# A change to a kernel

A Trainium2 kernel in Tile. Each change is traced through the code before it is run; then its result is given, and at the end why.

## The inputs

From the reference program:

~~~python
kernel_name = 'mk_seq_postln_d4_jaxref_r8_78e143'
~~~

The reference program's inputs, by name, type and shape:

~~~text
L0_attn_x: float32 [1, 1024, 256]
L0_attn_Wq: float32 [256, 2048]
L0_attn_Wk: float32 [256, 512]
L0_attn_Wv: float32 [256, 512]
L0_attn_Wo: float32 [2048, 256]
L0_attn_lam: float32 [16]
L0_ffn_Wr: float32 [256, 8]
L0_ffn_Wg: float32 [8, 256, 256]
L0_ffn_Wu: float32 [8, 256, 256]
L0_ffn_Wd: float32 [8, 256, 256]
L1_attn_Wq: float32 [256, 2048]
L1_attn_bq: float32 [2048]
L1_attn_Wk: float32 [256, 2048]
L1_attn_bk: float32 [2048]
L1_attn_Wv: float32 [256, 2048]
L1_attn_bv: float32 [2048]
L1_attn_Wo: float32 [2048, 256]
L1_attn_bo: float32 [256]
L1_ffn_w_gate_up: float32 [2048, 256]
L1_ffn_w_proj: float32 [256, 1024]
L2_attn_W_qkv: float32 [768, 256]
L2_attn_W_proj: float32 [256, 256]
L2_ffn_gate_W_packed: int32 [2048, 128]
L2_ffn_gate_scales: float32 [2048, 8]
L2_ffn_up_W_packed: int32 [2048, 128]
L2_ffn_up_scales: float32 [2048, 8]
L2_ffn_down_W_packed: int32 [256, 1024]
L2_ffn_down_scales: float32 [256, 64]
L3_attn_Wq: float32 [2048, 256]
L3_attn_Wk: float32 [512, 256]
L3_attn_Wv: float32 [512, 256]
L3_attn_Wo: float32 [256, 2048]
L3_attn_q_scale: float32 [128]
L3_attn_k_scale: float32 [128]
L3_ffn_router_w: float32 [64, 256]
L3_ffn_gate_up_proj: float32 [64, 128, 256]
L3_ffn_down_proj: float32 [64, 256, 64]
L3_ffn_shared_gate_w: float32 [64, 256]
L3_ffn_shared_up_w: float32 [64, 256]
L3_ffn_shared_down_w: float32 [256, 64]
L3_ffn_shared_expert_gate_w: float32 [1, 256]
~~~

## The kernel

This version passes the check below. Parts that the changes do not touch are left out, as marked.

~~~python
import math
from contextlib import ExitStack, contextmanager
import ml_dtypes
import numpy as np
import concourse.bass as bass
import concourse.tile as tile
from concourse import mybir
from concourse._compat import with_exitstack
from concourse.masks import make_causal_mask, make_identity
F32 = mybir.dt.float32
F32R = mybir.dt.float32r
BF16 = mybir.dt.bfloat16
# ... lines 13 to 17 left out
P = 128
T = 1024
NT = T // P
D = 256
NC = D // P
HALF = 512
PAD = 64
NEG = -1e30
LN_EPS = 1e-5
class Kit:
# ... lines 28 to 42 left out
    def scope(self, wide=2, **sizes):
        with ExitStack() as ctx:
            for n, b in sizes.items():
                self.pools[n] = ctx.enter_context(
                    self.tc.tile_pool(name=f"{n}_{self.count}", bufs=b, reuse_waits="tile")
# ... lines 48 to 58 left out
    def tile(self, pool, shape, dtype=F32, tag=None, bufs=None):
        self.count += 1
        tag = tag or pool
        return self.pools[pool].tile(
            list(shape), dtype, tag=tag, name=f"{tag}_{self.count}", bufs=bufs
        )
    def wide(self):
        return self.tile("wide", [P, 2 * HALF])
    def bank(self):
        return self.tile("bank", [P, HALF])
# ... lines 69 to 76 left out
    def constants(self):
# ... lines 78 to 99 left out
        self.xT = self.tile("state", [P, NC, PAD + T], tag="xT")
# ... lines 101 to 106 left out
        return self.tc.manual_schedule(engines={e.PE, e.Activation, e.DVE, e.Pool})
    def xcols(self, c, lo, n):
        return self.xT[:, c, PAD + lo : PAD + lo + n]
    def project(self, out, weight, lo, n):
        for c in range(NC):
            self.nc.tensor.matmul(
                out, lhsT=weight(c), rhs=self.xcols(c, lo, n), start=c == 0, stop=c == NC - 1
            )
    def project_rows(self, out, weight, lo, n=P):
        for c in range(NC):
            self.nc.tensor.matmul(
                out, lhsT=self.xcols(c, lo, n), rhs=weight(c), start=c == 0, stop=c == NC - 1
            )
    def transpose_two(self, t, split=False, parts=None):
        ps = self.bank()
        for c in range(NC):
            for i in range(2):
                at = (c * 2 + i) * P
                cols = slice(c, D, 2) if split else slice(c * P, (c + 1) * P)
# ... lines 126 to 128 left out
        ps = ps.rearrange("p (c n) -> p c n", c=NC)
# ... lines 130 to 133 left out
    def split2(self, x, high, low):
        self.nc.scalar.copy(high, x)
        self.nc.vector.tensor_tensor(low, x, high.bitcast(F32), ALU.subtract)
    def layernorm(self):
        for half in range(2):
# ... lines 139 to 141 left out
        tiles = range(4 * half, 4 * half + 4)
# ... lines 143 to 160 left out
    def exp_scores(self, scores, n, scale=None):
# ... lines 162 to 166 left out
        top, total, low = (st[:, i : i + 1] for i in range(3))
# ... lines 168 to 201 left out
    def ffn(self, chunks, count, hidden, beside=iter(())):
# ... lines 203 to 218 left out
    def add_ffn(self, acc, scale=None):
        nc = self.nc
        yT = [self.tile("p4", [P, T]) for _ in range(NC)]
        for half in range(2):
            cols = slice(half * HALF, (half + 1) * HALF)
# ... lines 224 to 242 left out
        for half in range(2):
# ... lines 244 to 259 left out
    def selector(self, n):
        t = self.tile("st", [3 * n, n], BF16, tag=f"select{n}", bufs=1)
        for i in range(3):
            cols = self.ident[: 3 * n, i * n : (i + 1) * n]
# ... lines 264 to 268 left out
class Pipe:
    def __init__(self, k):
        self.k, self.first, self.second, self.rest, self.queued = k, None, None, [], []
    def unit(self, query, key, blocks, pts, slot, scale=None):
# ... lines 273 to 275 left out
    def advance(self, new=None):
# ... lines 277 to 283 left out
        if self.second:
            probs, n, _, pts_, slot_ = self.second
            k.transpose_probs(probs, n // P, pts_, slot_)
        self.second = self.first
        self.first = None
# ... lines 289 to 300 left out
def window_masks(k):
# ... lines 302 to 304 left out
    for h in range(2):
        rows = slice(h * 64, h * 64 + 64)
        nc.gpsimd.memset(mask, 0.0)
        for first in range(2):
# ... lines 309 to 319 left out
    k.same = k.tile("mask", [P, P], BF16, tag="same")
    for h in (0, 64):
        rows = slice(h, h + 64)
# ... lines 323 to 326 left out
def attn0(k, a):
# ... lines 328 to 330 left out
    wk, wq, wo = [None] * 2, [None] * 4, [None] * 4
    def load_keys(i):
        wk[i] = k.weights(
            [P, NC, 512],
            a["L0_attn_Wk"][:, i * 512 : (i + 1) * 512].rearrange("(c p) f -> p c f", p=P),
        )
    def load(g):
        cols = slice(g * 512, (g + 1) * 512)
        wq[g] = k.weights(
            [P, NC, 512], a["L0_attn_Wq"][:, cols].rearrange("(c p) f -> p c f", p=P)
        )
# ... lines 342 to 348 left out
    wv = k.weights([P, NC, 512], a["L0_attn_Wv"].rearrange("(c p) f -> p c f", p=P))
    lam = k.tile("rope", [P, 4, 2], tag="lam", bufs=1)
    for pair in range(2):
# ... lines 352 to 359 left out
    def rotated(weight, half, first, second, scale):
        parts = []
# ... lines 362 to 378 left out
    keys, queries = {}, {}
    def operands(g, half):
        if half == 0:
            keys[g] = [k.tile("k", [P, PAD + T]) for _ in range(2)]
            for kt in keys[g]:
                nc.gpsimd.memset(kt[:, :PAD], 0.0)
        cols = slice(PAD + half * HALF, PAD + (half + 1) * HALF)
        yield from rotated(
            lambda i, c: wk[g // 2][:, c, (g % 2 * 2 + i) * P : (g % 2 * 2 + i + 1) * P],
            half, *(kt[:, cols].rearrange("p (b n) -> p b n", n=64) for kt in keys[g]), 0.125,
        )
        queries[g, half] = [k.tile("q", [P, 8, 2, 64]) for _ in range(2)]
        for pair in range(2):
            yield from rotated(
                lambda i, c: wq[g][:, c, (2 * pair + i) * P : (2 * pair + i + 1) * P],
                half, *(q[:, :, pair, :] for q in queries[g, half]), 1.0,
            )
    odd, even = [], []
    def make_values(t):
        vt = k.tile("v", [P, 512])
        ps = k.bank()
        k.project_rows(ps, lambda c: wv[:, c, :], t * P)
        nc.scalar.copy(vt, ps)
        odd.append(vt)
        vt = k.tile("v", [P, 512])
        if t == 0:
            nc.gpsimd.memset(vt[:64], 0.0)
        else:
            nc.sync.dma_start(out=vt[:64], in_=odd[t - 1][64:])
        nc.sync.dma_start(out=vt[64:], in_=odd[t][:64])
        even.append(vt)
    runs = [(g, half) for g in range(4) for half in range(2)]
    with k.in_order():
        for _ in operands(*runs[0]):
            pass
        units = [(g, t) for g in range(4) for t in range(NT)]
        ahead, made = iter(()), {}
        for i in range(len(units) + 3):
            ending = iter(())
            if i >= 3:
                g, t = units[i - 3]
                ending = attn0_values(k, t, g, made.pop(i - 3), (even, odd), wo[g])
            next(ending, None)
            if i - 1 in made:
                next(made[i - 1])
            if i < len(units):
                g, t = units[i]
                if t % 4 == 0:
                    for _ in ahead:
                        pass
                    at = i // 4 + 1
                    ahead = operands(*runs[at]) if at < len(runs) else iter(())
                    if t == 0 and 0 < g < 3:
                        load(g + 1)
                next(ahead, None)
                if g == 0:
                    make_values(t)
            next(ending, None)
            if i < len(units):
                made[i] = attn0_probs(k, t, g, queries[g, t // 4], keys[g], lam)
                next(made[i])
                if i % 2:
                    next(ahead, None)
            if i - 1 in made:
                made[i - 1] = next(made[i - 1])
            for _ in ending:
                pass
def attn0_probs(k, t, g, queries, keys, lam):
    nc = k.nc
    sc = k.wide()
    for r in range(2):
        rows = slice(r * 64, r * 64 + 64)
        mask = k.near_first if t == 0 else k.near
        nc.tensor.matmul(
            sc[:, r * HALF : (r + 1) * HALF].rearrange("p (f b n) -> p f b n", f=2, b=2),
            lhsT=k.same[rows], rhs=mask[rows].unsqueeze(1).to_broadcast([64, 2, 2, P]),
# ... lines 455 to 457 left out
    for f in range(2):
        for b in range(2):
            for r in range(2):
                rows = slice(r * 64, r * 64 + 64)
                nc.tensor.matmul(
                    sc[:, r, f, b, :],
                    lhsT=queries[f][rows, t % 4 * 2 + b].rearrange("p a n -> p (a n)"),
                    rhs=keys[f][rows, t * P + b * 64 : t * P + b * 64 + P],
# ... lines 466 to 473 left out
    for r in range(2):
        for f in range(2):
            for b in range(2):
                at = r * 4 + f * 2 + b
                nc.scalar.activation(
                    e[:, r, f, b, :], sc[:, r, f, b, :], AF.Exp, bias=top[:, at : at + 1],
                    accum_out=total[:, at : at + 1],
                )
    yield
    by = total.rearrange("p (r f b) -> p r f b", r=2, f=2)
# ... lines 484 to 490 left out
    for r in range(2):
        for b in range(2):
            nc.vector.scalar_tensor_tensor(
                diff[:, r, b, :], e[:, r, 1, b, :], factor[:, r, b : b + 1], e[:, r, 0, b, :],
                ALU.mult, ALU.add,
# ... lines 496 to 500 left out
    nc.vector.scalar_tensor_tensor(norm, by[:, :, 0, :], 1e-6, sums, ALU.mult, ALU.add)
# ... lines 502 to 506 left out
def attn0_values(k, t, g, four, values, wo):
    nc = k.nc
    ps = k.bank()
    for i in range(4):
        nc.tensor.transpose(ps[:, i * P : (i + 1) * P], four[:, i, :], k.ident)
    pt = k.tile("pt", [P, 2, 2, P])
    nc.scalar.copy(pt.rearrange("p r b n -> p (r b n)"), ps)
    yield
    out = k.bank()
    for b in range(2):
        nc.tensor.matmul(
            out[:, b * 256 : (b + 1) * 256].rearrange("p (r n) -> p r n", r=2),
            lhsT=values[b][t][:, g * P : (g + 1) * P], rhs=pt[:, :, b, :],
            start=True, stop=True,
        )
    oT = k.tile("ot", [P, 4, 2, 64])
    nc.scalar.copy(
# ... lines 524 to 540 left out
def ffn0(k, a):
    nc = k.nc
    blocks = 2 * T // P + 7
    gu = k.tile("gu", [P, 8, NC, 512])
    wd = k.tile("wd", [P, 8, NC, D])
    rows = k.tile("dram", [T, D], tag="moe_rows")
# ... lines 547 to 549 left out
    for tile_ in ternary_tiles[:2]:
        next(tile_)
    for half in range(2):
        nc.sync.dma_start(
            out=rows[half * HALF : (half + 1) * HALF, :].rearrange("(t p) d -> p t d", p=P),
            in_=k.x[:, 4 * half : 4 * half + 4, :],
        )
    for e in range(8):
        for i, n in enumerate(("L0_ffn_Wg", "L0_ffn_Wu")):
            nc.sync.dma_start(
                out=gu[:, e, :, i * D : (i + 1) * D], in_=a[n][e].rearrange("(c p) f -> p c f", p=P)
            )
        nc.sync.dma_start(out=wd[:, e], in_=a["L0_ffn_Wd"][e].rearrange("(c p) h -> p c h", p=P))
    def small(shape, dtype=F32):
        return k.tile("route", shape, dtype)
    before, all_ones = (k.tile("route", [P, P], BF16, tag=n, bufs=1) for n in ("before", "ones"))
# ... lines 566 to 570 left out
    count = k.tile("route", [P, P], I32, tag="count", bufs=1)
    nc.gpsimd.iota(count, pattern=[[1, P]], base=0, channel_multiplier=0)
    cols = k.tile("route", [P, P], tag="cols", bufs=1)
    nc.gpsimd.tensor_copy(cols, count)
    part = k.tile("route", [P, 1], I32, tag="part", bufs=1)
    nc.gpsimd.iota(part, pattern=[[1, 1]], base=0, channel_multiplier=1)
    place = k.tile("route", [P, 1], tag="place", bufs=1)
    nc.gpsimd.tensor_copy(place, part)
    ps = k.bank()[:, : NT * 8].rearrange("p (t e) -> p t e", t=NT)
    for t in range(NT):
        k.project_rows(ps[:, t, :], lambda c: wr[:, c, :], t * P)
# ... lines 582 to 587 left out
    chosen, mine = small([P, 2, NT]), k.tile("route", [P, 2, NT, 8], tag="mine", bufs=1)
    for i in range(2):
        nc.vector.tensor_copy(chosen[:, i, :], which[:, :, i])
    nc.vector.tensor_tensor(
        mine, cols[:, :8].unsqueeze(1).unsqueeze(1).to_broadcast([P, 2, NT, 8]),
# ... lines 593 to 596 left out
    nc.vector.tensor_tensor(taken[:, :NT, :], mine[:, 0], mine[:, 1], ALU.add)
# ... lines 598 to 608 left out
    nc.vector.tensor_scalar(number, rank[:, NT, :], 127.0, None, ALU.add)
    nc.vector.tensor_scalar(number, number, 7, None, ALU.logical_shift_right)
    sums = [small([P, 16]) for _ in range(4)]
# ... lines 612 to 614 left out
    for i, by in enumerate((1, 2, 4)):
        nc.vector.tensor_tensor(
            sums[i + 1][:, 8:], sums[i][:, 8:], sums[i][:, 8 - by : 16 - by], ALU.add
        )
    ends, starts = sums[3][:, 8:], sums[3][:, 7:15]
    at = k.tile("route", [P, NT, 8], tag="at", bufs=1)
    nc.vector.scalar_tensor_tensor(
        at, starts.unsqueeze(1).to_broadcast([P, NT, 8]), float(P), rank[:, :NT, :],
        ALU.mult, ALU.add,
    )
    nc.vector.tensor_tensor(
        mine, mine, at.unsqueeze(1).to_broadcast([P, 2, NT, 8]), ALU.mult
    )
    slot = small([P, 2 * NT])
    nc.vector.tensor_reduce(slot, mine.rearrange("p k t e -> p (k t) e"), axis=AX.X, op=ALU.add)
    slots = k.tile("route", [P, 2 * NT], I32, tag="slots", bufs=1)
# ... lines 631 to 634 left out
    is_column = k.tile("route", [P, 2 * NT, P], BF16, tag="is_column", bufs=1)
    is_block = k.tile("route", [P, 2, NT, 2, blocks], BF16, tag="is_block", bufs=1)
    nc.vector.tensor_tensor(
        is_column, cols.unsqueeze(1).to_broadcast([P, 2 * NT, P]),
        column.unsqueeze(2).to_broadcast([P, 2 * NT, P]), ALU.is_equal,
    )
    hit = k.tile("route", [P, 2, NT, blocks], tag="hit", bufs=1)
    nc.vector.tensor_tensor(
        hit.rearrange("p k t b -> p (k t) b"),
        cols[:, :blocks].unsqueeze(1).to_broadcast([P, 2 * NT, blocks]),
        block.unsqueeze(2).to_broadcast([P, 2 * NT, blocks]), ALU.is_equal,
    )
    nc.vector.tensor_scalar(is_block[:, :, :, 0, :], hit, place, None, ALU.mult)
    for i in range(2):
        nc.vector.tensor_tensor(
            is_block[:, i, :, 1, :], hit[:, i],
            cols[:, :NT].unsqueeze(2).to_broadcast([P, NT, blocks]), ALU.mult,
        )
    ps = k.bank()[:, : 2 * blocks].rearrange("p (i b) -> p i b", i=2)
# ... lines 654 to 658 left out
    low = small([P, blocks])
    nc.vector.tensor_copy(low, ps[:, 0, :])
    tokens = k.tile("route", [P, blocks], I32, tag="tokens", bufs=1)
    nc.vector.scalar_tensor_tensor(tokens, ps[:, 1, :], float(P), low, ALU.mult, ALU.add)
    passed = k.tile("route", [P, blocks, 7], tag="passed", bufs=1)
    nc.vector.tensor_tensor(
        passed, ends[:, :7].unsqueeze(1).to_broadcast([P, blocks, 7]),
        cols[:, :blocks].unsqueeze(2).to_broadcast([P, blocks, 7]), ALU.is_le,
    )
    expert = small([P, blocks])
    nc.vector.tensor_reduce(expert, passed, axis=AX.X, op=ALU.add)
    experts = k.tile("route", [P, blocks], I32, tag="experts", bufs=1)
    nc.vector.tensor_copy(experts, expert)
    prob = k.tile("route", [P, 2, NT], tag="prob", bufs=1)
    p1, p2 = prob[:, 0, :], prob[:, 1, :]
    nc.vector.tensor_tensor(p2, top[:, :, 1], top[:, :, 0], ALU.subtract)
    nc.scalar.activation(p2, p2, AF.Exp)
    nc.vector.tensor_scalar(p1, p2, 1.0, None, ALU.add)
# ... lines 677 to 684 left out
    for b in range(blocks):
        taken_rows[b] = k.tile("rows", [P, D])
        gather(taken_rows[b], rows, tokens[:, b : b + 1])
    def two_transposes(x):
        ps = k.bank()[:, :D]
# ... lines 690 to 692 left out
    def turned(b):
        xTs[b] = k.tile("xT", [P, NC, P])
        nc.vector.tensor_copy(xTs[b], two_transposes(taken_rows.pop(b)))
    def hidden(b):
        e = nc.tensor.value_load(experts[0:1, b : b + 1], min_val=0, max_val=7)
        ps, x = k.bank(), xTs.pop(b)
        for c in range(NC):
            nc.tensor.matmul(
                ps, lhsT=x[:, c, :], rhs=gu[:, bass.ds(e, 1), c, :],
# ... lines 702 to 707 left out
    def turned_hidden(b):
        e, h = hs.pop(b)
        hTs[b] = e, k.tile("hT", [P, NC, P])
        nc.scalar.copy(hTs[b][1], two_transposes(h))
    def down(b):
        e, h = hTs.pop(b)
        ps = k.bank()[:, :D]
        for c in range(NC):
            nc.tensor.matmul(
                ps, lhsT=h[:, c, :], rhs=wd[:, bass.ds(e, 1), c, :],
# ... lines 718 to 720 left out
        nc.scalar.copy(y, ps)
        nc.sync.dma_start(out=results[b * P : (b + 1) * P, :], in_=y)
    with k.in_order():
        turned(0)
        for b in range(blocks + 2):
# ... lines 726 to 733 left out
            tile_, late = divmod(b - 1, 2)
            if 0 <= tile_ < len(ternary_tiles):
                next(ternary_tiles[tile_], None)
                if not late and tile_ + 2 < len(ternary_tiles):
                    next(ternary_tiles[tile_ + 2])
    for t in range(NT):
        for i in range(2):
            y = k.tile("rows", [P, D])
            gather(y, results, slots[:, i * NT + t : i * NT + t + 1])
            nc.vector.scalar_tensor_tensor(
                k.x[:, t, :], y, prob[:, i, t : t + 1], k.x[:, t, :], ALU.mult, ALU.add
            )
def spread(k, select, combT, half):
    by = k.bank()[: select.shape[1]]
    k.nc.tensor.matmul(
        by, lhsT=select, rhs=combT[:, half * HALF : (half + 1) * HALF], start=True, stop=True
    )
    return by
def attn1(k, a):
# ... lines 753 to 757 left out
    wq, ws, queries, keys, values = [], {}, {}, {}, {}
    def load(g):
        cols = slice(g * 512, (g + 1) * 512)
        wk, wv = (
            k.weights([P, NC, 512], a[n][:, cols].rearrange("(c p) f -> p c f", p=P))
            for n in ("L1_attn_Wk", "L1_attn_Wv")
        )
        wo = k.weights([P, 4, D], a["L1_attn_Wo"][cols, :].rearrange("(h p) m -> p h m", p=P))
        bv = k.tile("bv", [P, 512])
        nc.sync.dma_start(out=bv, in_=a["L1_attn_bv"][cols].unsqueeze(0).to_broadcast([P, 512]))
        ws[g] = wk, wv, wo, bv
    for i in range(4):
        wq.append(
# ... lines 771 to 778 left out
    def make_queries(g, j):
        if j == 0:
            queries[g] = k.tile("q", [P, 4, T])
        ps = k.bank()[:, :256]
        k.project(ps, lambda c: wq[j // 4][:, c, (j % 4) * P : (j % 4 + 1) * P], g * 256, 256)
        nc.vector.tensor_scalar(
            queries[g].rearrange("p h (t j) -> p h t j", j=16)[:, :, :, j],
            ps.rearrange("p (h t) -> p h t", h=4), bq[:, j : j + 1], scale, ALU.add, ALU.mult,
        )
    def make_keys(g, h, half):
        if half == 0:
            keys[g, h] = k.tile("k", [P, T])
        ps, at = k.bank(), 4 * g + h
        k.project(ps, lambda c: ws[g][0][:, c, h * P : (h + 1) * P], half * HALF, HALF)
        nc.scalar.activation(
            keys[g, h][:, half * HALF : (half + 1) * HALF], ps, AF.Identity,
            bias=bk[:, at : at + 1],
        )
    def make_values(g, t):
        vt = values[g, t] = k.tile("v", [P, 512])
        ps = k.bank()
        k.project_rows(ps, lambda c: ws[g][1][:, c, :], t * P)
        nc.vector.tensor_tensor(vt, ps, ws[g][3], ALU.add)
    pieces = []
    for g in range(4):
        pieces += [(make_queries, g, j) for j in range(16)]
        pieces += [(make_keys, g, 0, 0)]
        pieces += [(make_values, g, t) for t in range(4)]
        pieces += [(make_keys, g, 0, 1)]
        pieces += [(make_keys, g, h, half) for h in (1, 2, 3) for half in range(2)]
        pieces += [(make_values, g, t) for t in range(4, 8)]
    done = set()
    def project_next():
        piece = pieces.pop(0)
        piece[0](*piece[1:])
        done.add(piece)
    def ensure(*piece):
        while piece not in done:
            project_next()
    units = [(g, h, half, s) for g in range(4) for h in range(4) for half in range(2) for s in range(4)]
# ... lines 819 to 832 left out
    def attend(g, h, half, pts):
        out = k.bank()
        for b in range(4 * half + 4):
            lo = max(0, b - 4 * half) * P
            nc.tensor.matmul(
                out[:, lo:], lhsT=values[g, b][:, h * P : (h + 1) * P],
# ... lines 839 to 842 left out
        oT = outs[g, h, half] = k.tile("ot", [P, HALF])
# ... lines 844 to 846 left out
    beside = ffn2_weights(k, a)
    with k.in_order():
        pipe = Pipe(k)
        for count, (g, h, half, s) in enumerate(units):
            if (h, half, s) == (0, 0, 1) and g < 3:
                load(g + 1)
            if s == 0:
                ensure(make_queries, g, 15)
                ensure(make_keys, g, h, half)
                pts = [k.tile("pt", [P, 4, HALF]) for _ in range(half + 1)]
            blocks = 4 * half + s + 1
            pipe.unit(
                queries[g][:, h, (blocks - 1) * P : blocks * P],
                lambda lo, n: keys[g, h][:, lo : lo + n], blocks, pts, s,
            )
            for _ in range(2):
# ... lines 863 to 865 left out
                if pieces[0][0] is make_values and pieces[0][2] >= 4 and g:
# ... lines 867 to 871 left out
            if s == 3:
                ensure(make_values, g, 4 * half + 3)
                pipe.then(attend(g, h, half, pts))
            for _ in range(2 if count % 4 == 3 else 1):
                next(beside, None)
        pipe.finish()
        for _ in beside:
            k.catch_up()
        k.catch_up()
def ternary(k, source, shape, out):
    nc = k.nc
    raw = k.tile("prep", shape, tag="raw", bufs=2)
# ... lines 884 to 886 left out
    size, sign, mean, over = (
        k.tile("prep", [P, HALF], BF16, tag=n, bufs=2) for n in ("size", "sign", "mean", "over")
# ... lines 889 to 892 left out
    ps = k.bank()
    nc.tensor.matmul(ps, lhsT=k.blocks, rhs=size, start=True, stop=True)
# ... lines 895 to 897 left out
    nc.vector.tensor_tensor(mean, mean, size, ALU.subtract)
    nc.vector.tensor_tensor(size, size, mean, ALU.add)
# ... lines 900 to 903 left out
def ffn1_weights(k, a):
    k.ternary = []
    for j in range(2):
        for n in ("gate", "up", "down"):
            k.ternary.append(k.tile("dram", [P, 2, HALF], BF16, tag=f"ternary_{n}{j}"))
            for i in range(2):
                out = k.ternary[-1][:, i, :]
                if n == "down":
                    at = (4 * j + 2 * i) * P
                    rows = a["L1_ffn_w_proj"][at : at + 2 * P, :]
                    rows = rows.rearrange("(n p) h -> p n h", p=P)
                    yield ternary(k, rows, [P, 2, D], out)
                else:
                    at = (j + (2 if n == "up" else 0)) * 512
                    rows = a["L1_ffn_w_gate_up"][i * P : (i + 1) * P, at : at + 512]
                    yield ternary(k, rows, [P, 512], out)
def ffn1(k, a):
    nc = k.nc
    tiles = [k.reload(t, F32R) for t in k.ternary]
    xs = [k.tile("parts", [P, NC, T], F32R) for _ in range(2)]
    for t in range(0, NT, 2):
        k.transpose_two(t, parts=xs)
    squares = k.tile("p4", [P, T])
    acc = [k.wide() for _ in range(NC)]
    def project(out, weight, lo):
        for c in range(NC):
            for i, part in enumerate(xs):
                nc.tensor.matmul(
                    out, lhsT=weight[:, c, :], rhs=part[:, c, lo : lo + HALF],
                    start=c == i == 0, stop=c == i == 1,
                )
    for i in range(8):
        gate, up, down = tiles[i // 4 * 3 : i // 4 * 3 + 3]
        cols = slice(i % 4 * P, (i % 4 + 1) * P)
        down = down.rearrange("p a (b h) -> p (a b) h", b=2)[:, i % 4, :]
        for half in range(2):
            g, u = k.bank(), k.bank()
            project(g, gate[:, :, cols], half * HALF)
            project(u, up[:, :, cols], half * HALF)
            s, h, square = (k.tile("t2", [P, HALF]) for _ in range(3))
            nc.scalar.activation(s, g, AF.Silu)
            nc.vector.tensor_tensor(h, s, u, ALU.mult)
            parts = [k.tile("t2", [P, HALF], F32R) for _ in range(2)]
            k.split2(h, *parts)
# ... lines 948 to 950 left out
            else:
                nc.scalar.activation(square, h, AF.Square)
                nc.gpsimd.tensor_tensor(total, total, square, ALU.add)
            for m in range(NC):
                for n, part in enumerate(parts):
                    nc.tensor.matmul(
                        acc[m][:, half * HALF : (half + 1) * HALF],
                        lhsT=down[:, m * P : (m + 1) * P], rhs=part,
                        start=i == n == 0, stop=i == 7 and n == 1,
                    )
    ps = k.bank()[:, :NT]
# ... lines 962 to 968 left out
def attn2(k, a):
    nc = k.nc
    wq, wk, wv = (
# ... lines 972 to 976 left out
    nc.vector.tensor_reduce(odd, k.ident[:, 1::2], axis=AX.X, op=ALU.add)
    nc.vector.tensor_scalar(sides, odd, -2.0, 1.0, ALU.mult, ALU.add)
    ones = []
    for pair in range(2):
        mark = k.tile("st", [P, 1])
        nc.vector.tensor_reduce(
            mark, k.ident.rearrange("p (h i) -> p h i", h=2)[:, :, 2 * pair : 2 * pair + 2],
            axis=AX.XY, op=ALU.add,
        )
        ones.append(k.tile("tops", [P, P], F32R, tag=f"ones{pair}", bufs=1))
        nc.vector.tensor_copy(ones[-1], mark.to_broadcast([P, P]))
    rows_of = []
    for shift, value in ((1, 1.0 / 16), (2, 1.0)):
        t = k.tile("tops", [P, 2 + HALF], F32R, tag=f"rows{shift}", bufs=1)
        nc.gpsimd.tensor_scalar(t[:, :2], k.ident[:, :2], 0.0, None, ALU.mult)
        for r in range(4):
            nc.gpsimd.tensor_scalar(
                t[:, 2:].rearrange("p (m r) -> p r m", r=4)[:, r, :], k.ident,
                value if r in (0, 2 // shift) else 0.0, None, ALU.mult,
            )
        rows_of.append((t, shift))
    pick = k.tile("const", [P, P], tag="pick")
    nc.gpsimd.tensor_copy(
        pick.rearrange("p (j i) -> p j i", i=32),
        k.ident[:, 16::32].unsqueeze(2).to_broadcast([P, 4, 32]),
    )
    tops = [k.tile("tops", [P, 4, P]) for _ in range(2)]
    for t in tops:
        nc.gpsimd.memset(t, 0.0)
    queries, keys = ([k.tile(n, [P, 2, T], F32R) for _ in range(4)] for n in "qk")
# ... lines 1007 to 1045 stand in the diff
        assert (ch, half) in ready
        for s in range(4):
            b = 4 * half + s
            for pair in range(2):
                to = top[:, s, 2 * pair :: 64]
                st = k.tile("st", [P, 2, 2]) if half else None
                for i, lo in enumerate((0, HALF)[: half + 1]):
                    n = min(HALF, (b + 1) * P - lo)
                    last = lo + n == (b + 1) * P
                    sc = k.wide().rearrange("p (h n) -> p h n", h=2)
                    for h in range(2):
                        nc.tensor.matmul(
                            sc[:, h, :n],
                            lhsT=queries[ch][rows(h, 64), pair, b * P : (b + 1) * P],
                            rhs=keys[ch][rows(h, 64), pair, lo : lo + n], start=True,
                            stop=not last, skip_group_check=True,
                        )
                    for h in range(2 if last else 0):
                        nc.tensor.matmul(
                            sc[:, h, n - P : n], lhsT=ident, rhs=causal, start=False, stop=True,
                            skip_group_check=True,
                        )
                    nc.vector.tensor_reduce(
                        st[:, i, :] if half else to, sc[:, :, :n], axis=AX.X, op=ALU.max,
                        negate=True,
                    )
                    if half and i:
                        nc.vector.tensor_tensor(to, st[:, 0, :], st[:, 1, :], ALU.min)
                    yield
        both = top.rearrange("p s (h i) -> p s h i", h=2)
        for pair in range(2):
            nc.vector.tensor_copy(both[:, :, :, 2 * pair + 1], both[:, :, :, 2 * pair])
# ... lines 1078 to 1085 stand in the diff
    def attend(ch, half, out):
# ... lines 1087 to 1095 stand in the diff
        for b in range(4 * half + 4):
            diag = b - 4 * half
            lo = max(0, diag) * P
            pt = k.tile("pt", [P, 4, HALF])
            for pair in range(2):
                sc = k.wide().rearrange("p (h n) -> p h n", h=2)
                for h in range(2):
                    nc.tensor.matmul(
                        sc[:, h, lo:], lhsT=keys[ch][rows(h, 64), pair, b * P : (b + 1) * P],
                        rhs=queries[ch][rows(h, 64), pair, half * HALF + lo : (half + 1) * HALF],
                        start=True, stop=False, skip_group_check=True,
                    )
                for h in range(2):
                    nc.tensor.matmul(
                        sc[:, h, lo:], lhsT=ones[pair][rows(h, 64), :],
                        rhs=found[ch, half][rows(h, 64), lo:], start=False, stop=True,
                        skip_group_check=True,
                    )
                two = pt[:, 2 * pair : 2 * pair + 2, :]
                nc.scalar.activation(two[:, :, lo:], sc[:, :, lo:], AF.Exp)
                if diag >= 0:
                    part = two[:, :, lo : lo + P]
                    nc.gpsimd.affine_select(
                        out=part, in_=part, compare_op=ALU.is_ge, fill=0.0, base=0,
# ... lines 1120 to 1122 left out
                if before:
                    apply(*before, pair)
            before = b, pt
        yield
        apply(*before, 1)
    def finish(ch, half, out, outs):
        sums = k.tile("ot", [P, HALF])
        nc.scalar.copy(sums, out)
        inv = k.tile("st", [P, 16], tag="inv", bufs=2)
        for j in range(4):
            nc.sync.dma_start(
                out=inv[rows(j), :],
                in_=sums[32 * j + 16 : 32 * j + 17, :].rearrange("p (c e) -> p c e", e=16),
            )
        for _ in range(4):
            yield
        nc.vector.reciprocal(inv, inv)
        for j in range(4):
            nc.sync.dma_start(
                out=sums[32 * j + 16 : 32 * j + 17, :].rearrange("p (c e) -> p c e", e=16),
                in_=inv[rows(j), :],
            )
        for _ in range(4):
            yield
        ps = k.bank()
        nc.tensor.matmul(ps, lhsT=pick, rhs=sums, start=True, stop=True)
        nc.vector.tensor_tensor(sums, sums, ps, ALU.mult)
        outs.append(sums)
        yield
        if ch < 3:
            return
        for s in range(4):
            project_out(half, s, outs)
            yield
        k.norm_half(half)
        yield
        for t in (0, 2):
            k.transpose_two(t, split=True)
            yield
    def project_out(half, s, outs):
        y = k.bank()[:, :D]
        for i in range(4):
            nc.tensor.matmul(
                y, lhsT=outs[i][:, s * P : (s + 1) * P], rhs=wo[:, i, :],
                start=i == 0, stop=i == 3,
            )
        k.add_rows(4 * half + s, y)
    def finish_last(out, outs):
        sums, inv = k.tile("ot", [P, HALF]), k.tile("ot", [P, HALF])
        outs.append(sums)
        nc.scalar.copy(sums, out)
        ps = k.bank()
        nc.tensor.matmul(ps, lhsT=pick, rhs=sums, start=True, stop=True)
        for s in range(4):
            cols = slice(s * P, (s + 1) * P)
            nc.vector.reciprocal(inv[:, cols], ps[:, cols])
            nc.vector.tensor_tensor(sums[:, cols], sums[:, cols], inv[:, cols], ALU.mult)
            project_out(1, s, outs)
        k.norm_half(1)
# ... lines 1182 to 1206 stand in the diff
                next(ahead)
            out = k.bank()
            for step, _ in enumerate(attend(ch, half, out)):
                next(ahead, None)
# ... lines 1211 to 1216 stand in the diff
                pass
            if (ch, half) != units[-1]:
                ending = finish(ch, half, out, outs[half])
                next(ending)
        finish_last(out, outs[1])
def dequantize(k, packed, scales, out):
    nc = k.nc
    for i in range(2):
        c = k.tile("prep", [P, HALF], I32, tag="c", bufs=1)
        v = k.tile("prep", [P, HALF], tag="v", bufs=1)
        def bits(mask):
            if i:
                nc.vector.tensor_scalar(
                    c, packed, 4, mask, ALU.logical_shift_right, ALU.bitwise_and
                )
            else:
# ... lines 1233 to 1235 left out
        nc.vector.tensor_scalar(v, c, 2.0, -8.0, ALU.mult, ALU.add)
        yield
        nc.vector.scalar_tensor_tensor(v, c, 2.0, v, ALU.subtract, ALU.max)
# ... lines 1239 to 1243 left out
        nc.vector.scalar_tensor_tensor(v, c, 4.0, v, ALU.subtract, ALU.mult)
# ... lines 1245 to 1248 left out
        k.later.append(scaled)
        yield
    yield
def ffn2_weights(k, a):
    nc = k.nc
    k.dequantized = []
    for j in range(4):
        cols = slice(j * 512, (j + 1) * 512)
        for n in ("gate", "up", "down"):
            packed = k.tile("prep", [P, HALF], I32, tag="packed", bufs=1)
            scales = k.tile("prep", [P, HALF], tag="scales", bufs=1)
            if n != "down":
                nc.sync.dma_start(out=packed, in_=a[f"L2_ffn_{n}_W_packed"][:, cols])
                nc.sync.dma_start(
                    out=scales,
                    in_=a[f"L2_ffn_{n}_scales"][:, cols].unsqueeze(1).to_broadcast([8, 16, 512]),
                )
            else:
# ... lines 1267 to 1272 left out
                for i in range(2):
                    rows = a["L2_ffn_down_scales"][(2 * j + i) * 8 : (2 * j + i + 1) * 8, :]
                    nc.sync.dma_start(
                        out=scales[:, i * D : (i + 1) * D],
                        in_=rows.unsqueeze(1).to_broadcast([8, 16, D]),
                    )
            out = k.tile("prep", [P, 2, HALF], tag="decoded", bufs=1)
            k.dequantized.append(k.tile("dram", [P, 2, HALF], tag=f"decoded_{n}{j}"))
            yield from dequantize(k, packed, scales, out)
            nc.sync.dma_start(out=k.dequantized[-1], in_=out)
def ffn2(k, a):
# ... lines 1284 to 1286 left out
    def chunks():
        for j in range(4):
            gate, up, down = (k.reload(t) for t in k.dequantized[3 * j : 3 * j + 3])
            down = down.rearrange("p i (n h) -> p i n h", n=2)
            for n in range(2):
                for i in range(2):
                    units = slice(n * 256 + i, (n + 1) * 256, 2)
                    yield (
                        P, lambda c, w=gate, s=units: w[:, c, s],
                        lambda c, w=up, s=units: w[:, c, s], down[:, i, n, :], None,
                    )
    def hidden(g, u, half, more):
        t, h = (k.tile("t2", [P, HALF]) for _ in range(2))
        nc.scalar.activation(t, g, AF.Square)
        nc.vector.tensor_scalar(t, t, 0.044715, 1.0, ALU.mult, ALU.add)
        nc.vector.tensor_tensor(t, g, t, ALU.mult)
        nc.scalar.activation(t, t, AF.Tanh, scale=0.7978845608028654)
        nc.vector.scalar_tensor_tensor(h, t, 1.0, g, ALU.add, ALU.mult)
# ... lines 1305 to 1307 left out
def attn3(k, a):
# ... lines 1309 to 1312 left out
    wk, wv = (
# ... lines 1314 to 1317 left out
    def load(g):
        cols = slice(g * 512, (g + 1) * 512)
        wq = k.weights(
            [P, NC, 512], a["L3_attn_Wq"][:, cols].rearrange("(c p) f -> p c f", p=P)
        )
        ws[g] = wq, k.weights(
            [P, 4, D], a["L3_attn_Wo"][cols, :].rearrange("(h p) m -> p h m", p=P)
# ... lines 1325 to 1328 left out
    raw, total, keys, values, queries, factors = {}, {}, {}, {}, {}, {}
    def make_rows(t):
        half = t // 4
        if t % 4 == 0:
            raw[half], total[half] = k.tile("raw", [P, 4, 512]), k.tile("st", [P, 16])
        ps = k.bank()
        k.project_rows(ps, lambda c: wk[:, c, :], t * P)
        rows = raw[half][:, t % 4, :]
        nc.vector.tensor_copy(rows, ps)
        waste = k.tile("t2", [P, P], tag="waste", bufs=2)
        for h in range(4):
            nc.scalar.activation(
                waste, rows[:, h * P : (h + 1) * P], AF.Square,
# ... lines 1342 to 1349 left out
    def make_keys(half, h):
        if half == 0:
            keys[h] = k.tile("k", [P, T])
        ps = k.bank()
# ... lines 1354 to 1357 left out
        nc.scalar.activation(
            keys[h][:, half * HALF : (half + 1) * HALF], ps, AF.Copy, scale=ks
        )
    def make_values(t):
        vt = values[t] = k.tile("v", [P, 512])
        ps = k.bank()
        k.project_rows(ps, lambda c: wv[:, c, :], t * P)
        nc.vector.tensor_copy(vt, ps)
    squares = {}
    def make_queries(g, half, h):
        qt = queries[g, half, h] = k.tile("q", [P, HALF])
        ps = k.bank()
        k.project(ps, lambda c: ws[g][0][:, c, h * P : (h + 1) * P], half * HALF, HALF)
# ... lines 1371 to 1373 left out
    def make_factors(g, half):
        ps = k.bank()
# ... lines 1376 to 1380 left out
        nc.scalar.copy(sums, ps)
        ps = k.bank()
# ... lines 1383 to 1388 left out
    pieces += [(make_values, t) for t in range(4)]
# ... lines 1390 to 1394 left out
    pieces += [(make_values, t) for t in range(4, 8)]
# ... lines 1396 to 1399 left out
        for half in range(2):
            pieces += [(make_queries, g, half, h) for h in range(4)] + [(make_factors, g, half)]
    done = set()
    def project_next():
        piece = pieces.pop(0)
        piece[0](*piece[1:])
        done.add(piece)
    def ensure(*piece):
        while piece not in done:
            project_next()
    def attend(g, b, pts):
        out = k.bank()
        for i in range(b + 1):
            nc.tensor.matmul(
                out, lhsT=values[i][:, g * P : (g + 1) * P], rhs=pts[i // 4][:, i % 4, :],
# ... lines 1415 to 1418 left out
        oT = k.tile("ot", [P, HALF])
# ... lines 1420 to 1422 left out
    with k.in_order():
        pipe = Pipe(k)
        count = 0
        for g in range(4):
            for b in range(NT):
# ... lines 1428 to 1430 left out
                pts = [k.tile("pt", [P, 4, HALF]) for _ in range(b // 4 + 1)]
                for h in range(4):
                    pipe.unit(
                        queries[g, b // 4, h][:, b % 4 * P : (b % 4 + 1) * P],
                        lambda lo, n: keys[g][:, lo : lo + n], b + 1, pts, h,
# ... lines 1436 to 1446 left out
def ffn3(k, a):
# ... lines 1448 to 1452 left out
    for t in range(NT):
        k.project_rows(logits[:, t, :], lambda c: wr[:, c, :], t * P)
    for t in range(NT):
        k.project_rows(gate[:, t : t + 1], lambda c: ws[:, c : c + 1], t * P)
    st = k.tile("st", [P, 3, NT])
    low, total, inv = (st[:, i, :] for i in range(3))
    probs, rest = (k.tile("t2", [P, NT, 64]) for _ in range(2))
    comb = k.tile("p4", [P, NT, 2, 33])
    shape = [P, NT, 64]
    nc.vector.tensor_reduce(low, logits, axis=AX.X, op=ALU.max, negate=True)
    nc.vector.tensor_tensor(probs, logits, low.unsqueeze(2).to_broadcast(shape), ALU.add)
    nc.scalar.activation(probs, probs, AF.Exp)
    nc.vector.tensor_reduce(total, probs, axis=AX.X, op=ALU.add)
# ... lines 1466 to 1471 left out
    nc.vector.tensor_tensor(probs, probs, rest, ALU.subtract)
    nc.vector.tensor_reduce(total, probs, axis=AX.X, op=ALU.add)
# ... lines 1474 to 1481 left out
    for group in range(2):
        parts = k.tile("p4", [P, NT, 3, 33])
        k.split3([parts[:, :, i, :] for i in range(3)], comb[:, :, group, :], [P, NT, 33])
        combT.append(k.transpose_comb(parts, 33))
    select = k.selector(33)
    def chunks():
        gu = wd = None
        for p in range(32):
            if p % 2 == 0:
                gu = k.weights(
# ... lines 1492 to 1496 left out
            if p % 4 == 0:
                wd = k.weights([P, 4, D], a["L3_ffn_down"][:, p * D : (p + 4) * D])
            at = (p % 2) * 256
            yield (
                P, lambda c, w=gu, s=slice(at, at + P): w[:, c, s],
                lambda c, w=gu, s=slice(at + P, at + 2 * P): w[:, c, s], wd[:, p % 4, :], p,
            )
        gu = k.weights([P, NC, P], a["L3_ffn_shared_gate_up"].rearrange("(c p) f -> p c f", p=P))
        wd = k.weights([64, D], a["L3_ffn_shared_down"])
        yield (64, lambda c: gu[:, c, :64], lambda c: gu[:, c, 64:], wd, 32)
    chosen = [None]
    def hidden(g, u, half, p):
        n = g.shape[0]
        group, at = (1, 32) if n == 64 else (p // 16, p % 16 * 2)
        if half == 0:
            chosen[0] = k.tile("t2", [99, n], BF16, tag="t1", bufs=4)
            nc.gpsimd.tensor_copy(
                chosen[0].rearrange("r (e u) -> r e u", u=64),
                select[:, at : at + n // 64].unsqueeze(2).to_broadcast([99, n // 64, 64]),
            )
        by = spread(k, chosen[0], combT[group], half)
        s, h = (k.tile("t2", [P, HALF])[:n] for _ in range(2))
        nc.scalar.activation(s, g, AF.Silu)
        nc.vector.tensor_tensor(h, s, u, ALU.mult)
        nc.vector.tensor_tensor(h, by, h, ALU.mult)
        return h
    k.add_ffn(k.ffn(chunks(), 33, hidden))
# ... lines 1524 to 1533 stand in the diff
}
@with_exitstack
def four_layers(ctx: ExitStack, tc: tile.TileContext, a, out):
    k = Kit(ctx, tc)
    nc = tc.nc
    nc.sync.dma_start(out=k.x, in_=a["L0_attn_x"].rearrange("(t p) d -> p t d", p=P))
    for stage in STAGES:
        with k.scope(**SCOPES[stage]):
            for t in () if stage in (ffn1, ffn2) else range(0, NT, 2):
                k.transpose_two(t)
            stage(k, a)
            if stage in (attn0, ffn0, attn1, attn3):
                k.layernorm()
    for half in range(2):
        nc.sync.dma_start(
            out=out[half * HALF : (half + 1) * HALF, :].rearrange("(t p) d -> p t d", p=P),
            in_=k.x[:, 4 * half : 4 * half + 4, :],
# ... lines 1551 to 1558 left out
def laid_out(inputs):
# ... lines 1560 to 1562 left out
    wq = a["L0_attn_Wq"].reshape(D, 8, 2, 2, 64)
    a["L0_attn_Wq"] = wq.transpose(0, 1, 3, 2, 4).reshape(D, 2048)
    wk = a["L0_attn_Wk"].reshape(D, 4, 2, 1, 64)
    a["L0_attn_Wk"] = np.broadcast_to(wk, (D, 4, 2, 2, 64)).reshape(D, 1024)
# ... lines 1567 to 1570 left out
    qkv = a.pop("L2_attn_W_qkv")
    for i, n in enumerate(("Wq", "Wk", "Wv")):
# ... lines 1573 to 1576 left out
    for n in ("gate", "up", "down"):
        for w in ("W_packed", "scales"):
            a[f"L2_ffn_{n}_{w}"] = a[f"L2_ffn_{n}_{w}"].T
# ... lines 1580 to 1585 left out
    gate_up = a.pop("L3_ffn_gate_up_proj").reshape(32, 2, 2, 64, D)
    a["L3_ffn_gate_up"] = gate_up.transpose(4, 0, 2, 1, 3).reshape(D, 64 * P)
    down = a.pop("L3_ffn_down_proj").reshape(32, 2, D, 64)
    a["L3_ffn_down"] = down.transpose(1, 3, 0, 2).reshape(P, 32 * D)
    a["L3_ffn_shared_gate_up"] = np.concatenate(
        [a.pop("L3_ffn_shared_gate_w"), a.pop("L3_ffn_shared_up_w")]
    ).T
    a["L3_ffn_shared_down"] = a.pop("L3_ffn_shared_down_w").T
# ... lines 1594 to 1608 left out
~~~

## The check

Each version is built for the chip and then run in the instruction-level simulator with its race detector on. The run must end, and the outputs must be finite and agree with the reference within bounds. A version can fail by a data race, a semaphore race, a deadlock, NaN or inf, wrong values, a read of memory that it has not written, or a refusal by the build. The simulator fills memory that was never written with NaN and refuses most reads of bytes that still belong to an earlier tile. Tile gives a tile its slot at its first write; tiles of one tag take their slots in the order in which the code first writes them, while other ready work may be reordered; a deadlock over slots is found when the kernel is built.

## Change 1, to the kernel above

~~~diff
--- before.py
+++ after.py
@@ -1007,39 +1007,67 @@
     ident, causal = (k.tile("tops", [P, P], BF16, tag=n, bufs=1) for n in ("ident_b", "causal_b"))
     nc.gpsimd.tensor_copy(ident, k.ident)
     nc.gpsimd.tensor_copy(causal, k.causal)
-    values, found, ready = [], {}, set()
-    def operands(c, half, engines):
-        cols = slice(half * HALF, (half + 1) * HALF)
-        ps = k.wide().rearrange("p (i n) -> p i n", i=2)
-        for i, w in enumerate((wq, wk)):
-            k.project(ps[:, i, :], lambda j: w[:, j, c * P : (c + 1) * P], half * HALF, HALF)
-        parts = [k.tile("parts", [P, 2, HALF], F32R) for _ in range(2)]
-        k.split2(ps, *parts)
-        yield
-        for i in range(2):
-            for n, to in enumerate((queries, keys)):
-                ps = k.wide().rearrange("p (i n) -> p i n", i=2)
-                t, shift = rows_of[n]
-                for pair in range(2):
-                    for part in range(2):
-                        at = 2 + (2 * i + pair) * P - part * shift
-                        nc.tensor.matmul(
-                            ps[:, pair, :], lhsT=t[:, at : at + P],
-                            rhs=parts[part][:, n, :], start=part == 0, stop=part == 1,
-                        )
-                to = to[2 * c + i][:, :, cols]
-                (engines[n].copy if engines[n] is nc.scalar else engines[n].tensor_copy)(to, ps)
-                if n:
-                    ready.add((2 * c + i, half))
+    found, ready = {}, set()
+    projected, parts, placed, whole = {}, {}, {}, set()
+    def project(*what):
+        n, c, half = what
+        projected[what] = k.bank()
+        k.project(
+            projected[what], lambda i: (wq, wk)[n][:, i, c * P : (c + 1) * P], half * HALF, HALF
+        )
+    def split_high(*what):
+        parts[what] = [k.tile("parts", [P, HALF], F32R) for _ in range(2)]
+        nc.scalar.copy(parts[what][0], projected[what])
+    def split_low(*what):
+        high, low = parts[what]
+        nc.vector.tensor_tensor(low, projected.pop(what), high.bitcast(F32), ALU.subtract)
+        whole.add(what)
+    def place(n, ch, half):
+        assert (n, ch // 2, half) in whole
+        (t, shift), (c, i) = rows_of[n], divmod(ch, 2)
+        ps = placed[n, ch, half] = k.wide().rearrange("p (i n) -> p i n", i=2)
+        for pair in range(2):
+            for part in range(2):
+                at = 2 + (2 * i + pair) * P - part * shift
+                nc.tensor.matmul(
+                    ps[:, pair, :], lhsT=t[:, at : at + P], rhs=parts[n, c, half][part],
+                    start=part == 0, stop=part == 1,
+                )
+    def take(copy, n, ch, half):
+        copy(
+            (queries, keys)[n][ch][:, :, half * HALF : (half + 1) * HALF],
+            placed.pop((n, ch, half)),
+        )
+        if n:
+            ready.add((ch, half))
+    def projections(half):
+        for c in range(2):
+            for n in range(2):
+                for step in (project, split_high, split_low):
+                    step(n, c, half)
+                    yield
+    def placements(*units):
+        for ch, half in units:
+            for n in range(2):
+                while (n, ch // 2, half) not in whole:
+                    yield
+                place(n, ch, half)
                 yield
-    def make_values(t):
-        vt = k.tile("v", [P, 16, 32])
-        nc.gpsimd.memset(vt[:, :, 16:], 0.0)
-        nc.gpsimd.memset(vt[:, :, 16:17], 1.0)
-        ps = k.bank()[:, :D]
-        k.project_rows(ps, lambda c: wv[:, c, :], t * P)
-        nc.vector.tensor_copy(vt[:, :, :16], ps.rearrange("p (h d) -> p h d", d=16))
-        values.append(vt.rearrange("p h d -> p (h d)"))
+                take(nc.scalar.copy, n, ch, half)
+    values = [k.tile("v", [P, 4, 16, 32]) for _ in range(2)]
+    for v in values:
+        nc.gpsimd.memset(v[:, :, :, 16:], 0.0)
+        nc.gpsimd.memset(v[:, :, :, 16:17], 1.0)
+    def value_rows(half):
+        for t in (0, 2):
+            ps = k.bank().rearrange("p (t f) -> p t f", t=2)
+            for i in range(2):
+                k.project_rows(ps[:, i, :], lambda c: wv[:, c, :], (4 * half + t + i) * P)
+            yield
+            nc.scalar.copy(
+                values[half][:, t : t + 2, :, :16], ps.rearrange("p t (h d) -> p t h d", d=16)
+            )
+            yield
     def rows(j, n=32):
         return slice(n * j, n * j + n)
     def maxima(ch, half, top):
@@ -1078,8 +1106,8 @@
         ps = k.bank()
         for s in range(4):
             nc.tensor.transpose(ps[:, s * P : (s + 1) * P], top[:, s, :], k.ident)
-        high = k.tile("parts", [P, HALF], F32R, tag="high", bufs=2)
-        tall = k.tile("parts", [P, HALF], F32R, tag="tall", bufs=3)
+        high = k.tile("parts", [P, HALF], F32R, tag="high", bufs=1)
+        tall = k.tile("parts", [P, HALF], F32R, tag="tall", bufs=2)
         nc.scalar.activation(high, ps, AF.Copy, scale=sides)
         nc.vector.scalar_tensor_tensor(tall, ps, odd, high.bitcast(F32), ALU.mult, ALU.add)
         found[ch, half] = tall
@@ -1087,9 +1115,9 @@
         def apply(b, pt, part):
             cols = slice(max(0, b - 4 * half, 2 * part) * P, (part + 1) * 256)
             for j in range(4 if cols.start < cols.stop else 0):
-                at = (4 * ch + j) * 32
                 nc.tensor.matmul(
-                    out[rows(j), cols], lhsT=values[b][:, at : at + 32], rhs=pt[:, j, cols],
+                    out[rows(j), cols], lhsT=values[b // 4][:, b % 4, 4 * ch + j, :],
+                    rhs=pt[:, j, cols],
                     start=b == part == 0, stop=b == 4 * half + 3, skip_group_check=True,
                 )
         before = None
@@ -1182,25 +1210,46 @@
     def in_turn(*steps):
         for step in steps:
             yield from step
-    def all_values(half):
-        for t in range(4):
-            make_values(4 * half + t)
-            yield
     with k.in_order():
-        first = in_turn(*(operands(c, 0, (nc.scalar, nc.vector)) for c in range(2)))
-        beside = in_turn(
-            first, *(operands(c, 1, (nc.scalar, nc.scalar)) for c in range(2)), all_values(1)
-        )
-        next(beside)
-        for _ in all_values(0):
-            pass
-        for _ in range(2):
-            next(beside)
         units = [(ch, half) for half in range(2) for ch in range(4)]
         ahead = in_turn(*(maxima(*u, tops[i % 2]) for i, u in enumerate(units)))
-        for step in range(11):
+        def maxima_steps(n):
+            for _ in range(n):
+                next(ahead)
+        first_values = value_rows(0)
+        project(0, 0, 0)
+        project(1, 0, 0)
+        split_high(0, 0, 0)
+        split_low(0, 0, 0)
+        split_high(1, 0, 0)
+        place(0, 0, 0)
+        split_low(1, 0, 0)
+        take(nc.scalar.copy, 0, 0, 0)
+        next(first_values)
+        place(1, 0, 0)
+        take(nc.vector.tensor_copy, 1, 0, 0)
+        for _ in range(3):
+            next(first_values)
+        maxima_steps(2)
+        project(0, 1, 0)
+        maxima_steps(2)
+        project(1, 1, 0)
+        split_high(0, 1, 0)
+        maxima_steps(1)
+        split_low(0, 1, 0)
+        place(0, 1, 0)
+        take(nc.scalar.copy, 0, 1, 0)
+        split_high(1, 1, 0)
+        maxima_steps(1)
+        split_low(1, 1, 0)
+        place(1, 1, 0)
+        take(nc.scalar.copy, 1, 1, 0)
+        maxima_steps(2)
+        placing = placements((2, 0), (3, 0), *((ch, 1) for ch in range(4)))
+        beside = in_turn(projections(1), value_rows(1))
+        for _ in range(3):
+            next(placing)
             next(ahead)
-            next(beside)
         outs, ending = {0: [], 1: []}, iter(())
         for ch, half in units:
             while (ch, half) not in found:
@@ -1211,6 +1260,8 @@
                 if half == 0 and step == 3:
                     next(ahead, None)
                 if step % 2:
+                    next(placing, None)
+                if (ch, half, step) > (0, 0, 1) or half:
                     next(beside, None)
                 next(ending, None)
             for _ in ending:
@@ -1524,10 +1575,10 @@
 STAGES = (attn0, ffn0, attn1, ffn1, attn2, ffn2, attn3, ffn3)
 SCOPES = {
     attn0: dict(wide=2, mask=1, rope=1, k=4, v=16, q=4, t=4, e=3, diff=4, pt=3, ot=3),
-    ffn0: dict(wide=0, gu=1, wd=1, route=8, rows=16, xT=3, s=3, h=3, hT=3, y=4, prep=1),
+    ffn0: dict(wide=0, gu=1, wd=1, route=8, rows=6, xT=3, s=3, h=3, hT=3, y=4, prep=1),
     attn1: dict(q=2, k=5, v=12, pt=3, p4=3, ot=8, bv=1, prep=1),
     ffn1: dict(p4=4, t2=15, parts=2),
-    attn2: dict(wide=3, q=4, k=4, v=8, pt=3, ot=6, tops=2, parts=2),
+    attn2: dict(wide=3, q=4, k=4, v=2, pt=3, ot=6, tops=2, parts=6),
     ffn2: dict(p4=3, t2=8),
     attn3: dict(q=12, k=4, v=8, pt=4, p4=3, ot=3, t2=4, raw=2),
     ffn3: dict(p4=4, t2=8),
~~~

### Trace

1. Hunks in order.
 - attn2 setup: `operands` (wide PSUM, yielding with nothing held) gives way to `project` (tag `bank`), `split_high`/`split_low` (tag `parts`), `place`/`take` (tag `wide`), and generators `projections`, `placements`, `value_rows`. `values` becomes two tiles [P,4,16,32].
 - `maxima` tail: `high` bufs 2→1, `tall` 3→2.
 - `apply`: lhsT becomes `values[b // 4][:, b % 4, 4 * ch + j, :]`.
 - Driver: hand-written prologue, then `placing` and `beside`.
 - Loop: `placing` at odd steps; `beside` at every step after (0,0,1).
 - SCOPES: ffn0 `rows` 16→6; attn2 `v` 8→2, `parts` 2→6.

2. Space in attn2, per partition. Old: parts 2×4 KiB, high 2×2, tall 3×2, which is 18 KiB; v 8×2 = 16 KiB. New: parts 6×2, high 2, tall 2×2, again 18 KiB; v 2×8 = 16 KiB. No growth. ffn0 shrinks.

3. ffn0 `rows=6`. Gathers into `taken_rows` fill 23 tiles (16+7), so 16 slots already had to recycle through `turned(b)`, whose `two_transposes` ends the use of `taken_rows[b]`. With 6, gather b waits for `turned(b-6)`, which precedes `turned(b)`. Whether a Pool instruction behind the gathers feeds the DVE earlier depends on omitted lines; nothing printed shows a cycle.

4. Values. `[:, :, :, 16:]` is set to 0 and column 16 to 1; `value_rows(0)` takes four nexts (project, copy, project, copy), filling t = 0..3 columns 0..15. The lhsT is [P,32], as before. Half 1 comes at beside nexts 13–16, before any half-1 attend. All read bytes have a writer.

5. `ready` asserts. (0,0) is set by `take(nc.vector.tensor_copy, 1, 0, 0)`. `place` takes ch, so `place(1, 1, 0)` and its take set (1,0), before the ninth maxima next. Placing #3 takes key 2, giving (2,0); #5 gives (3,0). (0,1) arrives at #9, before unit 4 starts in attend(2). These hold.

6. `parts` slots, 6, two per (n,c,half). (1,1,0) reuses (0,0,0), last read by `place(0, 1, 0)`, already issued. (1,1,1) reuses (0,0,1), last read by `place(0,1,1)` at placing #9, attend(1) step 3; its `split_high` is beside next 11, the same step but after placing. Tight, but ordered.

7. `tall` with 2. Unit i+1 is found during attend(i), and unit i+2 only in attend(i+1). At most two are live. `high` is read only by the `scalar_tensor_tensor` after it. One buffer suffices.

8. PSUM slots. `wide` is [P, 1024] fp32 = 4 KiB, two banks; `wide=3` takes 6 of the 8 banks that the Trainium skill's PSUM page gives per partition. So `bank` can have at most 2 slots, whatever the omitted lines of `scope` compute.
 Prologue: `project(0,0,0)` and `project(1,0,0)` hold both. Each `split_low` releases one before `value_rows` needs one. Later `project(0,1,0)` and `project(1,1,0)` again hold both; the maxima steps between them use `wide` only (8 steps of unit 0, whose transposes come at the ninth next). No third bank is asked for.

9. Banks in attend(0). Can three be live at once? Maxima nexts before the loop: 2+2+1+1+2 = 8, plus 3 in the `placing` loop, total 11. A half-0 unit has 4×2×1 = 8 yields, so unit 1's tail runs at next 17. In attend(0): step 0 → 12, step 1 → 13, step 2 → 14, step 3 → 15 and, by `if half == 0 and step == 3`, 16; step 4 → 17. So at step 4 the first call, `next(ahead, None)`, reaches `ps = k.bank()` and the four transposes.

10. Holders at that point. `beside` starts at step 2: `project(0,0,1)` writes a bank; step 3 is `split_high`; step 4 is `split_low`, called after `next(ahead, None)`. So that bank is still held: its last reader, `nc.vector.tensor_tensor(low, projected.pop(what), ...)`, follows in code.
 The other is `out`. It is first written by `apply(*before, pair)` at b = 1, pair 0. The attend yield in that loop is in omitted lines 1120–1122; with one yield per pair, on either side of `apply`, that write is issued no later than the start of step 3. `out` stays held until `finish` copies it. Both slots are occupied.

11. Can the transposes simply wait? They need the projected bank released by `split_low(0,0,1)` on DVE. In code order on DVE, ahead of that comes unit 1's `nc.vector.scalar_tensor_tensor(tall, ps, odd, high...)`, which reads the transposes' output. `with k.in_order():` uses `manual_schedule` for PE, Activation, DVE and Pool, so DVE keeps code order. The other holder is no way out: `out` needs later PE matmuls of attend(0), queued behind the transposes. The cycle is transposes → split_low → tall → transposes.

12. Was this present before? Old `operands` took `wide` and split it before its yield, and `make_values` allocated and consumed its bank within one step; `out` plus one transient fitted in 2. The change is what holds a bank across steps. A second instance: attend(1) starts at 21, so unit 2's transposes come at next 25, step 3, while `project(1,1,1)` from step 2 is unsplit.

13. `wide` across steps: a placed tile is held over two steps, leaving two slots for scores and maxima, each released directly after its use. With a free pool this suffices.

14. Weighing: memory contents, shapes and the other slot counts hold. The three-banks-in-two-slots demand at attend(0) step 4 does not depend on timing. The forecast is that slot allocation finds a cycle when the kernel is built; the remaining doubt is the unseen yield placement and how strictly the manual schedule follows code.

Verdict before the run: it deadlocks (chance of passing: 10 in 100).

### Result

The version deadlocked.

~~~text
DeadlockException: Deadlock detected!
Tile w_2542_10605 (needed by I-10606, InstDMACopy from kernel.py::75) is waiting for a slot of tag 'w' of pool 'w' (bufs=10); all of that tag's slots are held by w_2047_8169, w_2048_8171, w_2049_8173, w_2050_8175, w_2472_10337, w_2473_10339, w_2474_10341, w_2507_10471, w_2508_10473, w_2509_10475.
Tile bank_2127_8477 (needed by I-8478, InstMatmult from kernel.py::1108) is waiting for a slot of tag 'bank' of pool 'bank_2042' (bufs=2); all of that tag's slots are held by bank_2109_8385, bank_2119_8433.
If the tiles on a line above must be live at the same time, raise bufs= for their tag or give some of them another tag.
  line 1656, in kernel: with tile.TileContext(nc) as tc:
~~~

## Trying a fix

Steps 9 to 12 found it: bank_2127 is the transposes' `ps` at line 1108; its two slots, bank_2109 and bank_2119, are `out` and `project(0, 0, 1)`. Each bank taken by `beside` must be released within its step; `value_rows` also holds one across a yield.

~~~diff
--- before.py
+++ after.py
@@ -1044,7 +1044,9 @@
         for c in range(2):
             for n in range(2):
+                yield
+                yield
                 for step in (project, split_high, split_low):
                     step(n, c, half)
-                    yield
+                yield
     def placements(*units):
         for ch, half in units:
@@ -1061,8 +1063,8 @@
     def value_rows(half):
         for t in (0, 2):
+            yield
             ps = k.bank().rearrange("p (t f) -> p t f", t=2)
             for i in range(2):
                 k.project_rows(ps[:, i, :], lambda c: wv[:, c, :], (4 * half + t + i) * P)
-            yield
             nc.scalar.copy(
                 values[half][:, t : t + 2, :, :16], ps.rearrange("p t (h d) -> p t h d", d=16)
~~~

Inside the loop, `beside` now holds no bank across a yield, so `out` and one short-lived bank fit in two slots. Each `split_low` and value copy keeps its step, so `whole`, `ready` and the reuse of `parts` keep their order. The `w` line is likely a consequence of the stalled attention. The remaining risk is a fault that the deadlock hid, in the `wide` slots or in the values; it seems small. Chance of passing: 84 in 100.

The patched version passed the check.

The pass confirms that no slot cycle is left; the patched version was not run on a chip. It cures the fault, giving up the stagger that put `project`, `split_high` and `split_low` in separate steps. "must be released within its step" is too strong: a bank may cross a yield where no third is asked for before its release, or where that release does not wait for the third. The `value_rows` hunks were not tested alone.

## Why change 1 failed

The deciding rule is that a PSUM slot is handed on only after its tile's last use, and `with k.in_order():` fixes by the code where that use stands on each engine. Before the change `operands` split a `wide` tile before its yield and `make_values` emptied its bank in one step, so no projection held a bank while the tail of `maxima` asked for one.

On a chip. The build stops while the instructions are being ordered, so no program exists and nothing reaches a chip.

The trace in hindsight. The forecast was right, and by the true cause; steps 8 to 11 decided it. The failing run confirms `bufs=2` and, through the tile numbers, the one yield per pair that step 10 assumed for left-out lines. That yield stands before `apply`, since the only lines left out of that loop, 1120 to 1122, come before `if before:`.

Step 12 is false where it says "attend(1) starts at 21". After the per-pair yields `attend` has one more printed `yield`, so it makes 9 steps for half 0. With the extra next at step 3, attend(0) takes nexts 12 to 21 and attend(1) starts at 22. Next 25 still falls in step 3 with `project(1,1,1)` unsplit; that second instance was not reached. The patched version removes it too, since that projection and its split now share step 4.

Step 13's "held over two steps" falls short where one attend follows another: `place(0, 2, 1)` at attend(1) step 7 is taken at attend(2) step 1, three steps later. The number of `wide` slots held stays the same.

Step 3 left `rows=6` open. The message names no tile of that tag, and the patched version keeps it and passes, so it closes no cycle there.

To carry over. When a change splits a produce-and-consume step into generator steps, list which tiles stay live across each yield. Where they fill all slots of a tag, check whether another generator can ask for that tag before the releasing instruction comes up. It is a deadlock if that instruction stands, in the fixed engine order, behind one that needs what the asker makes, and no other holder of a slot of that tag can release it without the asker either.
